# A change to a kernel

A Trainium2 kernel in raw Bass. Each change is traced through the code before it is run; then its result is given, and at the end why.

## The inputs

From the reference program:

~~~python
kernel_name = 'mk_gnn_preln_d2_gnn_r8_1de512'
~~~

The reference program's inputs, by name, type and shape:

~~~text
x: float32 [6250, 64]
src: int32 [200000]
dst: int32 [200000]
edge_type_32: int32 [200000]
edge_weight: float32 [200000]
L0_gnn_weight: float32 [4, 64, 64]
L0_gnn_w_comp: float32 [32, 4]
L0_gnn_bias: float32 [64]
L1_gnn_W1_l: float32 [64, 32]
L1_gnn_b1: float32 [32]
L1_gnn_W1_r: float32 [64, 32]
L1_gnn_W2_l: float32 [32, 64]
L1_gnn_b2: float32 [64]
L1_gnn_W2_r: float32 [32, 64]
~~~

## The kernel

This version passes the check below. Parts that the changes do not touch are left out, as marked.

~~~python
from contextlib import ExitStack
import concourse.bass as bass
from concourse import mybir
def gnn_kernel(nc, x, src, dst, etype, weight_e, w_basis, w_comp, bias,
               w1_l, b1, w1_r, w2_l, b2, w2_r, out):
    f32, bf16, i32, u32 = mybir.dt.float32, mybir.dt.bfloat16, mybir.dt.int32, mybir.dt.uint32
    f16, f8 = mybir.dt.float16, mybir.dt.float8e4
    ALU, ACT, AX = mybir.AluOpType, mybir.ActivationFunctionType, mybir.AxisListType.X
    P = 128
    N, D = x.shape
    E = src.shape[0]
    NB, NR = w_basis.shape[0], w_comp.shape[0]
    HID = w1_l.shape[1]
    EPS = 1e-5
    TPG = 4
    WIN = 24
    U = 8
    SUB = 128
    BLK = -(-E // (P * SUB))
    FULL_T = E // SUB
    REST = E - FULL_T * SUB
    GROUPS = -(-(-(-E // SUB)) // (TPG * U)) * U
    STEPS = GROUPS // U
    GB = P // TPG
    GALL = BLK * GB
    TALL = BLK * P
    NBLK = -(-N // P)
# ... lines 28 to 33 stand in the diff
    XH = (XN + 2) // 2
    ST = U * TPG
    PAD = 1_000_000
    WD = 8
    WCOL = WD * NBLK
    WVIS = 3
    WPS = 2 * U
    NW = WPS * STEPS
    WP, WC = 112, NW // 112
    HW = WPS // 2
    HDST = HW * WD
    HALVES = 2 * STEPS
    EXACT = 16
    CH = 8
    FULLC = HALVES // CH
    RESTH = HALVES - FULLC * CH
    NBUF = 3
    TRIPS = FULLC // NBUF
    H3W = 3 * HID + 1
    STEPS_A = 4
    PERIODS = STEPS // STEPS_A
    SRC_A = 4
    RING = 6
    HIDB = 8
    UNITS = [(NBLK - 1, 1)] + [(NBLK - 1 - HIDB * e, HIDB) for e in range(1, (NBLK - 1) // HIDB + 1)]
    LOAD_AT, MULT_AT, ADD_AT = 1, 4, 6
    PAIRS = 2 * PERIODS - 1
# ... lines 61 to 69 stand in the diff
    tables = [nc.dram_tensor(f"table{k}", (N, D), f32).ap() for k in range(3)]
    meta_dram = nc.dram_tensor("meta_dram", (2, GALL), i32).ap()
    tiles_dram = nc.dram_tensor("tiles_dram", (2, TALL), f32).ap()
    keys_dram = nc.dram_tensor("keys_dram", (TALL, SUB * 2), f32).ap()
    start_dram = nc.dram_tensor("start_dram", (NW,), i32).ap()
    types_dram = nc.dram_tensor("types_dram", ((STEPS + 2) * ST * SUB,), i32).ap()
    a_dram = nc.dram_tensor("a_dram", (HALVES + 3, P, NBLK * HDST // 2), bf16).ap()
    with ExitStack() as ctx:
        def sb(name, shape, dt):
            return ctx.enter_context(nc.sbuf_tensor(name, shape, dt))
        def sem(name):
            return ctx.enter_context(nc.semaphore(name))
# ... lines 82 to 99 left out
        types = sb("types", [P, U * SUB], i32)
        types_hot = sb("types_hot", [P, U * SUB], bf16)
# ... lines 102 to 108 left out
        arena_win = sb("arena_win", [P, NW + WVIS * (P + WCOL) + WCOL // 2], f32)
# ... lines 110 to 120 left out
        a_half = edge_rows_f[:, :, :, :].rearrange("p a b e -> p (a b e)")[:, 0:NBLK * HDST // 2].bitcast(f8).rearrange(
            "p (h b d) -> p h b d", h=2, b=NBLK)
        above_sum = sb("above_sum", [P, NW], f32)
        base_bc = above_sum[:, 0:GALL].bitcast(i32)
        neg_exact = sb("neg_exact", [P, 1], f32)
        faults = sb("faults", [P, 8], f32)
        fault_i = sb("fault_i", [1, 1], i32)
        ones = sb("ones", [P, 1], f32)
        from_parts = sb("from_parts", [H3W, HID + 1], f32)
# ... lines 130 to 140 left out
        wts = sb("wts", [P, 2, TPG, NB, WIN], f32)
        x_rel = sb("x_rel", [P, TPG], f32)
        x_hot = sb("x_hot", [P, TPG, WIN], f32)
        x_wts = sb("x_wts", [P, TPG, NB, WIN], f32)
        acc = sb("acc", [P, 2, ACCW], f32)
# ... lines 146 to 152 left out
        rows_flat = rows[:, :, :, :].rearrange("p u t d -> p (u t d)")
# ... lines 154 to 162 left out
        parts1 = parts_all[:, 2:NBLK + 2, :]
        parts_use = arena_rows[:, NBLK * D + PW_A:NBLK * D + PW_A + SRC_A * H3W // 2].bitcast(bf16).rearrange(
            "p (b c) -> p b c", c=H3W)
        sums_a = arena_coef[0:H3W, 0:NBLK * P]
        sums_st = acc[:, 1, 0:NBUF * 512].rearrange("p (n c) -> p n c", n=NBUF)
        hid_t = acc[0:HID, 1, NBUF * 512:(NBUF + 2) * 512]
        hid_at = (NBUF + 2) * 512
        hid_c, rest_c = (acc[:, 1, hid_at + n * HIDB * HID:hid_at + (n + 1) * HIDB * HID].rearrange(
            "p (q c) -> p q c", c=HID) for n in range(2))
        parts_at = hid_at + 2 * HIDB * HID
        parts2 = acc[:, 1, parts_at:parts_at + PW].bitcast(bf16)[:, 0:NBLK * H3W].rearrange(
            "p (b c) -> p b c", c=H3W)
        node_rows_a = sb("node_rows_a", [P, XN + 2, D], f32)
        xa = node_rows_a[:, 0:NBLK, :]
# ... lines 177 to 184 stand in the diff
        xc = sb("xc", [P, NBLK, D], f32)
        right1 = xc[:, 0:NBLK, 0:HID]
# ... lines 187 to 203 left out
        recip_cnt = sb("recip_cnt", [P, NBLK], f32)
        basis_sb = sb("basis_sb", [P, 2, D], f32)
        w1_sb = sb("w1_sb", [D, 2 * HID], f32)
        w2l_sb = sb("w2l_sb", [H3W, D], f32)
        w2r_sb = sb("w2r_sb", [HID, D], f32)
# ... lines 209 to 214 stand in the diff
        iota_near = ps[:, 2, 2 * ST * NB + P:2 * ST * NB + P + WIN]
        iota_l = ps[:, 2, 2 * ST * NB:2 * ST * NB + P]
# ... lines 217 to 226 left out
        types_loaded = sem("types_loaded")
# ... lines 228 to 255 left out
        coef_done = sem("coef_done")
# ... lines 257 to 260 left out
        idx_ready = sem("idx_ready")
        idx_ready_sage = sem("idx_ready_sage")
        gathers_begun = sem("gathers_begun")
        gathered = [sem(f"gathered{u}") for u in range(U)]
        onehot_ready = sem("onehot_ready")
        wts_ready = sem("wts_ready")
        mm_done = sem("mm_done")
# ... lines 268 to 277 left out
        win_read = sem("win_read")
        copies_begun = sem("copies_begun")
        pe_waited = sem("pe_waited")
        a_stored = [sem(f"a_stored{h}") for h in range(2)]
# ... lines 282 to 294 left out
        faults_mm = sem("faults_mm")
        faults_in = sem("faults_in")
        fault_known = sem("fault_known")
        a_loaded = [sem(f"a_loaded{b}") for b in range(NBUF)]
# ... lines 299 to 304 stand in the diff
        rest_mm = sem("rest_mm")
        rest_copied = sem("rest_copied")
        nodes_done = sem("nodes_done")
        chunk_step = sem("chunk_step")
        recip_begun = sem("recip_begun")
        sums_mm = sem("sums_mm")
        hid_ready = sem("hid_ready")
        hid_tr = sem("hid_tr")
# ... lines 313 to 315 left out
        out_mm = sem("out_mm")
# ... lines 317 to 335 left out
        def fixed(n):
            return lambda k, c=0: n * k + c
        def pair(q):
            return q % 2 == 0, q // 2
        def pair_needs(q):
            upper, j = pair(q)
# ... lines 342 to 348 stand in the diff
            upper, j = pair(q)
            if q >= PAIRS:
                return q - PAIRS, SRC_A * PERIODS - 2, 3
            c, g = (j, t - 1) if upper else (t - 1, j)
# ... lines 353 to 358 stand in the diff
            full = FULL_T // P
            for dram, tile, s in ((dst, dst_rows, s_dst), (src, src_rows, s_src), (weight_e, wgt_rows, s_wgt)):
                if s is s_wgt:
                    sp.wait_ge(s_src, 48)
                sp.dma_start(tile[:, 0:full, :],
                             dram[0:full * P * SUB].rearrange("(b p e) -> p b e", p=P, e=SUB)).then_inc(s, 16)
                left = FULL_T - full * P
                sp.dma_start(tile[0:left, full, :],
                             dram[full * P * SUB:FULL_T * SUB].rearrange("(p e) -> p e", e=SUB)).then_inc(s, 16)
                sp.dma_start(tile[left:left + 1, full, 0:REST],
                             dram[FULL_T * SUB:E].rearrange("(p e) -> p e", p=1)).then_inc(s, 16)
# ... lines 370 to 374 left out
            def load_types(first_tile):
                rows_t = types_dram[bass.ds(first_tile * SUB, ST * SUB)].rearrange(
                    "(a g t e) -> a t g e", a=1, t=TPG, e=SUB)
                for t in range(TPG):
                    sp.dma_start(types[t * NR:(t + 1) * NR, :].rearrange("p (g e) -> p g e", e=SUB),
                                 rows_t[:, t, :, :].to_broadcast([NR, U, SUB])).then_inc(types_loaded, 16)
# ... lines 381 to 417 left out
            def load_keys(it, s):
                sp.wait_ge(hots_ready, it(WPS, s + 1))
                first = sp.snap(regs[s], min_val=0, max_val=FULL_T * SUB + SUB)
# ... lines 421 to 426 left out
            def step(it, last=False):
# ... lines 428 to 430 left out
                sp.wait_ge(win_read, it(WPS, 2))
# ... lines 432 to 437 left out
                sp.wait_ge(win_read, it(WPS, HW + 2))
# ... lines 439 to 444 left out
            with sp.Fori(0, PERIODS) as t:
                for r in range(STEPS_A):
                    step(in_period(t, r))
# ... lines 448 to 469 stand in the diff
                             ).then_inc(a_loaded[buf], 16)
            sp.wait_ge(fault_known, 1)
            fault = sp.value_load(fault_i[0:1, 0:1], min_val=0, max_val=1)
            with sp.If(fault < 1):
                sp.wait_ge(idx_ready, GROUPS + U)
                for h in range(2):
                    sp.wait_ge(a_stored[h], 16 * (STEPS + 1 + h))
# ... lines 477 to 497 stand in the diff
        @block.gpsimd
        def _(pool):
# ... lines 500 to 503 left out
            pool.iota(nodes_i[:, :], [[P, STEPS - 2]], base=P, channel_multiplier=0).then_inc(pool_consts, 1)
# ... lines 505 to 508 left out
            pool.iota(wbase_i[:, :], [[WCOL, NW]], base=0, channel_multiplier=0).then_inc(pool_consts, 1)
# ... lines 510 to 512 left out
            pool.memset(from_parts[:, :], 0.0).then_inc(pool_consts, 1)
# ... lines 514 to 516 left out
            for n, (base, wide) in enumerate(((0, HID + 1), (-(HID + 1), HID), (-(2 * HID + 1), HID))):
                if n:
                    pool.wait_ge(from_parts_step, n)
                ins = pool.affine_select(out=from_parts[:, 0:wide], in_=from_parts[:, 0:wide],
                                         compare_op=ALU.not_equal, fill=1.0, base=base,
                                         pattern=[[-1, wide]], channel_multiplier=1)
                ins.then_inc(from_parts_step if n < 2 else pool_consts, 1)
            pool.memset(faults[:, :], 0.0).then_inc(pool_consts, 1)
# ... lines 525 to 535 stand in the diff
                    ).then_inc(gathered[u], 16)
            def gathers(k, ready):
                with pool.Fori(0, STEPS) as it:
# ... lines 539 to 544 left out
            for c in range(WC):
                pool.indirect_dma_start(
                    key_rows[:, c, :], None, keys_dram,
                    bass.IndirectOffsetOnAxis(ap=tile_cnt_i[0:WP, c:c + 1].bitcast(u32), axis=0),
# ... lines 549 to 557 stand in the diff
                for k in (1, 2):
                    pool.wait_ge(table_stored, 32 * k + 32)
                    gathers(k, idx_ready_sage)
            pool.nop()
        @block.scalar
        def _(act):
# ... lines 564 to 572 left out
            for first in (0, HID + 1, 2 * HID + 1):
                act.dma_start(w2l_sb[first:first + HID, :], w2_l).then_inc(s_consts, 16)
# ... lines 575 to 577 left out
            act.sem_inc(win_read, 2)
# ... lines 579 to 616 left out
            tiles = act.alloc_register("act_tiles")
# ... lines 618 to 625 left out
            def load_tile(t, q, tiles_read):
                upper, j = pair(q)
                group = t - 1 if isinstance(t, int) else act.snap(period, min_val=0, max_val=PERIODS - 2)
                if q == 0:
                    act.wait_ge(tile_mm, tiles_read)
                    act.sem_inc(copies_begun, 1)
                    act.wait_ge(parts_ready, t * STEPS_A + 1)
                    act.activation(parts_use[:, :, :], parts_all[:, bass.ds(group * SRC_A, SRC_A), :],
                                   ACT.Copy).then_inc(parts_use_ready, 1)
                    act.wait_ge(a_stored[0], t * (16 * STEPS_A) + 16)
                    act.sem_inc(copies_begun, 1)
                    act.wait_ge(a_stored[1], t * (16 * STEPS_A) + 32)
                    act.sem_inc(copies_begun, 1)
                else:
                    act.wait_ge(tile_mm, tiles_read)
                    act.sem_inc(copies_begun, 1)
                words, row = SRC_A * HDST // 2, NBLK * HDST // 2
                if upper:
                    at = group * words + ((j * CH + 1) * P * row - HDST)
                    skip = 0
                else:
                    skip = HDST if j == 0 else 0
                    at = group * (CH * P * row) + (P * row + j * words - HDST + skip)
                from_dram = a_flat[bass.ds(at, CH * P * row)].rearrange(
                    "(h p n) -> p h n", h=CH, p=P)[:, :, 0:words - skip]
                into = ring[q % RING].bitcast(bf16)[:, :, skip:words]
                act.dma_start(into, from_dram).then_inc(tile_loaded[q % RING], 16)
# ... lines 653 to 670 left out
            def blk_transposed(i, j):
                act.wait_ge(blk_tr, i(1, 1))
                act.activation(blk_t[:, j, :], blk_banks[j][1][0:D, 0:P], ACT.Copy).then_inc(blk_t_ready, 1)
# ... lines 674 to 679 left out
            def step(it, t, r):
                for u in range(U):
# ... lines 682 to 690 left out
                    for j in range(2):
                        s = 2 * u + j
                        act.wait_ge(win_mm, it(WPS, s + 3))
                        if s % HW == 0:
                            act.wait_ge(a_stored[s // HW], it(16, 16))
# ... lines 696 to 699 left out
                        act.wait_ge(win_read, it(WPS, s + 2))
                        act.activation(above[:, :], win, ACT.Relu, bias=neg_exact[:, 0:1],
                                       accum_out=above_sum[:, bass.ds(it(WPS, s), 1)]).then_inc(win_read, 1)
                    act.wait_ge(mm_done, it(U, U + u + 1))
# ... lines 704 to 707 left out
            with act.Fori(0, PERIODS) as t:
                for r in range(STEPS_A):
                    step(in_period(t, r), t, r)
# ... lines 711 to 720 stand in the diff
            def copy_hidden(e, w):
                act.wait_ge(hid_tr, e + 1)
                for q in range(0, w, 4):
                    wide = min(w - q, 4) * P
                    act.activation(hid_t[:, q * P:q * P + wide], ps[0:HID, 5 if q == 0 else NBUF, 0:wide],
                                   ACT.Copy).then_inc(hid_t_ready, 1)
            def store_out(f):
                act.wait_ge(out_ready, f + 1)
                first, last = f * 4, min(f * 4 + 4, NBLK)
                if last < NBLK:
                    act.dma_start(out[first * P:last * P, :].rearrange("(b p) d -> p b d", p=P),
                                  g_rows[:, first:last, :]).then_inc(s_out, 16)
# ... lines 733 to 743 stand in the diff
                    copy_sums(f + 1, f % NBUF if f < FULLC else NBUF, f % NBUF, 512 if f < FULLC else RESTH * HDST)
# ... lines 745 to 748 left out
                act.wait_ge(s_out, 16 * (FULLC + 1))
            with act.Else():
                act.wait_ge(var_ready, 2)
                act.activation(stat[:, 3, 0:NBLK], stat[:, 2, 0:NBLK], ACT.Sqrt).then_inc(std_ready, 1)
                for k in (1, 2):
# ... lines 754 to 756 left out
                    with act.Fori(0, STEPS) as it:
                        for u in range(U):
                            act.wait_ge(mm_done, it * U + (GROUPS * k + u + 1))
# ... lines 760 to 766 left out
        def _(dve):
            def chain(step, base=0):
                done = [0]
                def link(ins):
                    done[0] += 1
                    ins.then_inc(step, 1)
                    dve.wait_ge(step, base + done[0])
# ... lines 774 to 802 left out
            last = dst_rows_f[:, BLK - 1, :]
# ... lines 804 to 952 left out
            def blk_layer(n, i, j, b):
                if n == 0:
                    dve.wait_ge(blk_mm, i(1, 1))
                    dve.tensor_tensor(blk_rows[:, j, :], blk_banks[j][0][:, 0:D], bias_bc[:, :],
                                      ALU.add).then_inc(blk_step[j], 1)
                else:
                    dve.wait_ge(x_loaded[j], 16 if j else i(16, 16))
                    dve.wait_ge(blk_step[j], blk_done(i, j, 1))
                    dve.scalar_tensor_tensor(out=xb[:, b, :].rearrange("p a d -> p (a d)"), in0=blk_rows[:, j, :],
                                             scalar=0.0, in1=blk_x[:, j, :], op0=ALU.max, op1=ALU.add
                                             ).then_inc(blk_x_ready, 1)
# ... lines 964 to 1041 left out
            def add_last(q):
                n = tiles_before(PERIODS) + q
                if q >= IN_LOOP:
                    dve.wait_ge(tile_added, n + 1)
                add_tile(PERIODS, q, n + 2, LAST_BANKS[q % 2])
            def aggregate(k):
# ... lines 1048 to 1059 left out
                def step(it, t, r):
                    dve.load(regs[0:U], meta[0:1, 0, bass.ds(it(U), U)])
                    dve.load(regs[U:2 * U], meta[0:1, 1, bass.ds(it(U), U)])
                    for u in range(U):
# ... lines 1064 to 1081 left out
                        with dve.If(extra > 0):
                            dve.reg_mov(x_base, regs[u])
                            with dve.Fori(0, extra) as j:
# ... lines 1085 to 1097 left out
                                into = acc[0:parts, 0:nb,
# ... lines 1099 to 1137 left out
                add_sums(1, dve.snap(prev, min_val=0, max_val=N - 1), fixed(STEPS), 0)
                dve.wait_ge(psum_free, (GROUPS + 1) * (k + 1) + 1)
                dve.nop().then_inc(sums_ready, 1)
# ... lines 1141 to 1176 stand in the diff
                return v.unsqueeze(2).to_broadcast([P, NBLK, w])
            def per_feature(v, w):
                return v.unsqueeze(1).to_broadcast([P, NBLK, w])
            def transposed(n, p, into):
                for q in range(-(-NBLK // 4)):
                    w = min(4, NBLK - 4 * q) * P
                    dve.wait_ge(node_mm, n + q + 1)
                    dve.tensor_copy(into[:, q * 512:q * 512 + w], ps[0:p, q % 8, 0:w]).then_inc(ps_read, 1)
            NQ = -(-NBLK // 4)
            xb_v, g_v, xc_v = xb[:, :, :], g_rows, xc[:, 0:NBLK, :]
            def general():
# ... lines 1188 to 1193 left out
                dve.nop().then_inc(node_in, 1)
# ... lines 1195 to 1210 left out
                hid = g_v[:, :, 0:HID]
# ... lines 1212 to 1214 left out
                dve.nop().then_inc(table_rows_ready, 1)
                dve.nop().then_inc(node_in, 1)
# ... lines 1217 to 1219 left out
                dve.nop().then_inc(node_in, 1)
                dve.wait_ge(node_mm, 4 + 2 * NQ)
                link(dve.tensor_tensor(xb_v, xb_v, banks(D), ALU.add))
                link(dve.tensor_tensor(xb_v, xb_v, per_feature(b2_bc[:, :], D), ALU.add))
                aggregate(2)
                dve.wait_ge(node_mm, 5 + 2 * NQ)
                link(dve.tensor_tensor(g_v, banks(D), per_node(recip_cnt[:, :], D), ALU.mult))
# ... lines 1227 to 1233 stand in the diff
                link(dve.tensor_scalar(rc.unsqueeze(2), sums[:, :, HID:HID + 1], 1.0, None, ALU.max))
                dve.sem_inc(recip_begun, 1)
                link(dve.reciprocal(rc, rc))
                link(dve.tensor_tensor(hid, sums[:, :, 0:HID], rc.unsqueeze(2).to_broadcast([P, w, HID]), ALU.mult))
                link(dve.tensor_tensor(hid, hid, right1[:, blk0:blk0 + w, :], ALU.add))
                dve.tensor_scalar(hid, hid, 0.0, None, ALU.max).then_inc(hid_ready, 1)
# ... lines 1240 to 1247 left out
                dve.nop().then_inc(parts2_ready, 1)
            def add_root(e, link):
                blk0, w = UNITS[e]
# ... lines 1251 to 1253 left out
                dve.tensor_tensor(nodes, nodes, b2_bc[:, :].unsqueeze(1).to_broadcast([P, w, D]),
                                  ALU.add).then_inc(nodes_done, 1)
            def output(e, blk0, w):
                res = g_rows[:, blk0:blk0 + w, :]
                dve.wait_ge(out_mm, e + 1)
                dve.tensor_tensor(res, ps[:, 4, 0:w * D].rearrange("p (q c) -> p q c", c=D),
                                  recip_cnt[:, blk0:blk0 + w].unsqueeze(2).to_broadcast([P, w, D]),
                                  ALU.mult).then_inc(out_step, 1)
                dve.wait_ge(out_step, e + 1)
# ... lines 1263 to 1269 stand in the diff
                add_root(len(UNITS) - 1, link)
                dve.wait_ge(nodes_done, len(UNITS))
# ... lines 1272 to 1278 stand in the diff
                dense()
            dve.nop()
        @block.tensor
        def _(pe):
            pe.sem_inc(mm_done, U)
            pe.sem_inc(tile_mm, 1)
# ... lines 1285 to 1341 left out
            def blk_transpose(i, j):
                pe.wait_ge(blk_normed, i(1, 1))
                pe.sem_inc(pe_waited, 1)
                pe.transpose(blk_banks[j][1][0:D, 0:P], blk_rows[:, j, :], ident[:, :]).then_inc(blk_tr, 1)
            def blk_times_w1(i, j):
                pe.wait_ge(blk_t_ready, i(1, 1))
                pe.matmul(blk_banks[j][0][:, D:2 * D], blk_t[:, j, :], w1_sb[:, :],
                          start=True, stop=True).then_inc(blk_w1_mm, 1)
            tiles = pe.alloc_register("pe_tiles")
# ... lines 1351 to 1354 left out
            def multiply_tile(t, q, loaded, added, bank):
                upper, j = pair(q)
# ... lines 1357 to 1364 stand in the diff
                if q >= PAIRS:
                    tile_parts = [parts1[:, b, :] for b in range(SRC_A * PERIODS - 2, NBLK)]
                elif upper:
                    tile_parts = [parts_use[:, n, :] for n in range(SRC_A)]
                else:
                    tile_parts = [parts_all[:, SRC_A * j + n, :] for n in range(SRC_A)]
                for n in range(2 if not upper and j == 0 and q < PAIRS else 0, len(tile_parts)):
                    ins = pe.matmul(ps[0:H3W, bank, 0:512], tile_parts[n],
                                    tile[:, :, n * HDST:(n + 1) * HDST],
                                    start=n == (2 if not upper and j == 0 and q < PAIRS else 0),
                                    stop=n == len(tile_parts) - 1)
                ins.then_inc(tile_mm, 1)
            def multiply_tile_of(t, q):
                with pe.If(t > pair_needs(q)):
                    pe.reg_add(loads[q % RING], loads[q % RING], 16)
                    multiply_tile(t, q, pe.snap(loads[q % RING]), pe.snap(tiles) + 1, 7)
# ... lines 1381 to 1387 stand in the diff
                    for u in range(U):
                        if k == 0 and u == 0 and not isinstance(t, int):
# ... lines 1390 to 1396 stand in the diff
                                products(2, x_hot[:, :, :], x_wts[:, :, :, :], k, u).then_inc(x_mm_done, 1)
                                pe.reg_add(x_seen, x_seen, 1)
                        if k == 0:
# ... lines 1400 to 1406 stand in the diff
                        if k == 0:
                            window(it, u, 1)
# ... lines 1409 to 1448 left out
            def dense(f, blocks, lo, hi):
                buf, bank, halves = f % NBUF, f % NBUF if f < FULLC else NBUF, CH if f < FULLC else RESTH
                if lo == 0:
                    pe.wait_ge(a_loaded[buf], 16 * (f // NBUF + 1))
# ... lines 1453 to 1455 left out
                for q in range(lo, hi):
                    b = blocks[q]
                    ins = pe.matmul(ps[0:H3W, bank, 0:halves * HDST], parts2[:, b, :],
                                    a_buf[buf][:, 0:halves, b * HDST:(b + 1) * HDST],
# ... lines 1460 to 1473 stand in the diff
                    ins = pe.transpose(ps[0:HID, 5 if q < 4 else NBUF, q % 4 * P:(q % 4 + 1) * P], hid_c[:, q, :],
                                       ident[:, :])
                ins.then_inc(hid_tr, 1)
            def times_w2r(e):
                pe.wait_ge(hid_t_ready, sum(-(-w // 4) for _, w in UNITS[:e + 1]))
                pe.sem_inc(pe_waited, 1)
# ... lines 1480 to 1484 left out
                ins.then_inc(root_mm, 1)
            def sums_out(f):
# ... lines 1487 to 1493 stand in the diff
                    pe.wait_ge(parts2_ready, e + 2)
# ... lines 1495 to 1523 stand in the diff
                begin_outputs(len(UNITS) - 1)
                for f in range(2, FULLC + 1):
# ... lines 1526 to 1534 left out
            pe.wait_ge(s_consts, CONST_DMAS)
# ... lines 1536 to 1547 stand in the diff
                pe.wait_ge(sums_ready, 1)
# ... lines 1549 to 1585 left out
~~~

## The check

Each version is built for the chip and then run in the instruction-level simulator with its race detector on. The run must end, and the outputs must be finite and agree with the reference within bounds. A version can fail by a data race, a semaphore race, a deadlock, NaN or inf, wrong values, a read of memory that it has not written, or a refusal by the build. The simulator fills memory that was never written with NaN and refuses most reads of bytes that still belong to an earlier tile.

## Change 1, to the kernel above

~~~diff
--- before.py
+++ after.py
@@ -28,6 +28,7 @@
     NREST = N - (NBLK - 1) * P
     ACCW = NBLK * P + WIN
     XMAX = -(-N // WIN)
+    PAD_TILES = [max(0, min(TPG, GROUPS * TPG - (U - 1 - u) * TPG - -(-E // SUB))) for u in range(U)]
     XN = N // P
     XREST = N - XN * P
     KEYS_AFTER = 2
@@ -61,9 +62,12 @@
     IN_LOOP = 2 * (U - 2)
     LOADED_IN_LOOP = 2 * (U - 1)
     TILES_LAST = PAIRS + FULLC
-    AHEAD = IN_LOOP + 3
-    LOADED_AHEAD = AHEAD + RING
+    SPARE = 3
+    IN_RING = IN_LOOP + RING
+    LAST_BLOCKS = NBLK - (SRC_A * PERIODS - 2)
     LAST_BANKS = (7, 5)
+    SUM_BANKS = (4, 7)
+    BEFORE_W1 = IN_LOOP + 5
     assert XN + 1 == NBLK and 0 < XREST < P and NR * TPG == P and D == 64 and WP * WC == NW and NW * WD == NBLK * P
     assert CH * HDST == 512 and TRIPS * NBUF == FULLC and RESTH > 0
     assert STEPS == PERIODS * STEPS_A + 1 and PERIODS == FULLC and RESTH == 2 and NBLK == SRC_A * PERIODS + 1
@@ -177,8 +181,6 @@
         g_rows = node_rows_a[:, 0:NBLK, :]
         ring = [node_rows_a[:, :, :].rearrange("p j d -> p (j d)")[:, n * 512:(n + 1) * 512].bitcast(f8).rearrange(
             "p (h n) -> p h n", h=CH) for n in range(RING)]
-        last_tiles = [acc[:, 0, n * 512:(n + 1) * 512].bitcast(f8).rearrange("p (h n) -> p h n", h=CH)
-                      for n in range(FULLC)]
         NT = FULL_T + 1
         tile_rows = node_rows_a[0:1, :, :].rearrange("p j d -> p (j d)")[:, 0:2 * NT].rearrange(
             "p (k t) -> p k t", k=2)
@@ -209,6 +211,16 @@
         bias_bc = sb("bias_bc", [P, D], f32)
         b1_bc = sb("b1_bc", [P, HID], f32)
         b2_bc = sb("b2_bc", [P, D], f32)
+        spare_tiles = [flat[:, n * 512:(n + 1) * 512].bitcast(f8).rearrange("p (h n) -> p h n", h=CH)
+                       for flat, n in ((types[:, :], 0), (types[:, :], 1), (types_hot[:, :].bitcast(f32), 0))]
+        LAST_WORDS = CH * LAST_BLOCKS * HDST // 4
+        last_homes = [rows_flat, wts[:, :, :, :, :].rearrange("p j t b w -> p (j t b w)"),
+                      x_wts[:, :, :, :].rearrange("p t b w -> p (t b w)"),
+                      arena_win[:, NW:NW + WVIS * (P + WCOL)]]
+        last_tiles = [home[:, n * LAST_WORDS:(n + 1) * LAST_WORDS].bitcast(f8).rearrange("p (h n) -> p h n", h=CH)
+                      for home, room in zip(last_homes, (5, 2, 1, 4)) for n in range(room)]
+        FROM_ROWS = 8
+        assert len(last_tiles) == FULLC
         ps = ctx.enter_context(nc.psum_tensor("ps", [P, 8, 512], f32))
         blk_banks = [(ps[:, 6, :], ps[:, 6, P:2 * P]), (ps[:, 0, :], ps[:, 1, :])]
         coef = ps[:, 2, ST * NB:2 * ST * NB].rearrange("p (t b) -> p t b", b=NB)
@@ -299,6 +311,7 @@
         parts_ready = sem("parts_ready")
         parts_use_ready = sem("parts_use_ready")
         tile_loaded = [sem(f"tile_loaded{n}") for n in range(RING)]
+        spare_loaded = [sem(f"spare_loaded{n}") for n in range(SPARE)]
         last_loaded = [sem(f"last_loaded{n}") for n in range(FULLC)]
         tile_mm = sem("tile_mm")
         tile_added = sem("tile_added")
@@ -342,7 +355,12 @@
             return j if upper else j + 1
         def tiles_before(t):
             return (t - 1) * (t - 1)
+        def ring_place(q):
+            return q if q < IN_RING else q - SPARE
+        def spare_place(q):
+            return q - IN_RING if IN_RING <= q < IN_RING + SPARE else None
         def ring_loads(q):
+            q = ring_place(q)
             earlier = sum(1 for t in range(1, PERIODS) for n in range(2 * t - 1) if n % RING == q % RING)
             return 16 * (earlier + q // RING + 1)
         def tile_source(t, q):
@@ -353,6 +371,13 @@
             first, blocks = (SRC_A * g - 2, SRC_A)
             return c, first, blocks
         CONST_DMAS = 16 * (NB + 6 + 3)
+        LAST_BY_ACT = 6
+        def load_last(eng, c):
+            words = LAST_BLOCKS * HDST // 2
+            first = (SRC_A * PERIODS - 2) * HDST // 2
+            eng.dma_start(last_tiles[c].bitcast(bf16),
+                          a_dram[c * CH + 1:(c + 1) * CH + 1, :, first:first + words].rearrange("h p n -> p h n")
+                          ).then_inc(last_loaded[c], 16)
         @block.sync
         def _(sp):
             sp.wait_ge(s_pad, 3)
@@ -448,22 +473,30 @@
             step(fixed(STEPS - 1), True)
             def load_tile(q):
                 c, first, blocks = tile_source(PERIODS, q)
-                if q < PAIRS:
-                    sp.wait_ge(tile_mm, tiles_before(PERIODS) + q - RING + 2)
-                    into, loaded = ring[q % RING], tile_loaded[q % RING]
+                if spare_place(q) is not None:
+                    into, loaded = spare_tiles[spare_place(q)], spare_loaded[spare_place(q)]
                 else:
-                    into, loaded = last_tiles[q - PAIRS], last_loaded[q - PAIRS]
+                    place = ring_place(q)
+                    sp.wait_ge(tile_mm, tiles_before(PERIODS) + place - RING + 2)
+                    into, loaded = ring[place % RING], tile_loaded[place % RING]
                 sp.dma_start(into.bitcast(bf16)[:, :, 0:blocks * HDST // 2],
                              a_dram[c * CH + 1:(c + 1) * CH + 1, :,
                                     first * HDST // 2:(first + blocks) * HDST // 2].rearrange("h p n -> p h n")
                              ).then_inc(loaded, 16)
             sp.wait_ge(a_stored[1], 16 * (STEPS + 1))
-            for q in range(LOADED_IN_LOOP, IN_LOOP + RING):
+            sp.wait_ge(types_loaded, (STEPS + 1) * (16 * TPG))
+            sp.wait_ge(coef_done, STEPS)
+            for q in range(IN_RING, IN_RING + SPARE):
+                load_tile(q)
+            for q in range(LOADED_IN_LOOP, IN_RING):
                 load_tile(q)
             sp.wait_ge(win_read, STEPS * WPS + 2)
             store_half(HALVES, 1)
-            for q in range(IN_LOOP + RING, LOADED_AHEAD):
+            sp.wait_ge(mm_done, GROUPS + U)
+            for q in range(IN_RING + SPARE, PAIRS):
                 load_tile(q)
+            for c in range(LAST_BY_ACT, FULLC):
+                load_last(sp, c)
             def load_matrix(chunk, buf, halves=CH):
                 sp.dma_start(a_buf[buf][:, 0:halves, :].bitcast(bf16),
                              a_dram[chunk * CH + 1:chunk * CH + 1 + halves, :, :].rearrange("h p n -> p h n")
@@ -477,21 +510,15 @@
                 sp.wait_ge(coef_done, STEPS)
                 sp.wait_ge(mm_done, GROUPS + U)
                 sp.wait_ge(blk_summed, STEPS + 2)
-                for q in range(PAIRS, TILES_LAST):
-                    load_tile(q)
-                for q in range(LOADED_AHEAD, PAIRS):
-                    load_tile(q)
                 for f in range(FULLC + 1):
-                    if f == 1:
-                        sp.wait_ge(tile_mm, tiles_before(PERIODS) + TILES_LAST + 1)
                     if f == 2:
                         sp.wait_ge(sums_mm, len(UNITS))
                     if f >= NBUF:
                         sp.wait_ge(conv_mm, f - NBUF + 1)
                     load_matrix(f, f % NBUF, CH if f < FULLC else RESTH)
             with sp.Else():
-                for q in range(AHEAD, LOADED_AHEAD):
-                    sp.wait_ge(tile_loaded[q % RING], ring_loads(q))
+                sp.wait_ge(tile_added, tiles_before(PERIODS) + TILES_LAST + 1)
+                sp.wait_ge(rest_mm, 1)
                 sp.dma_start(xb[:, 0:NBLK - 1, :], node_rows(x, 0, NBLK - 1)).then_inc(s_xb, 16)
                 sp.dma_start(xb[0:NREST, NBLK - 1, :], x[(NBLK - 1) * P:N, :]).then_inc(s_xb, 16)
             sp.nop()
@@ -525,11 +552,11 @@
             pool.memset(acc[:, 1, :], 0.0).then_inc(pool_consts, 1)
             pool.wait_ge(table_stored, 32)
             pool.wait_ge(tiles_stored, 32)
-            def gather_group(k, ready, it, u):
+            def gather_group(k, ready, it, u, tiles=TPG):
                 pool.wait_ge(ready, it * U + (GROUPS * max(k - 1, 0) + u + 1))
                 pool.wait_ge(mm_done, it * U + (GROUPS * k + u + 1))
                 pool.sem_inc(gathers_begun, 1)
-                for t in range(TPG):
+                for t in range(tiles):
                     pool.indirect_dma_start(
                         rows[:, u, t, :], None, tables[k],
                         bass.IndirectOffsetOnAxis(ap=idx[:, u, t:t + 1].bitcast(u32), axis=0),
@@ -549,9 +576,12 @@
                 ).then_inc(key_rows_in, 16)
             for u in range(KEYS_AFTER, U):
                 gather_group(0, idx_ready, 0, u)
-            with pool.Fori(1, STEPS) as it:
+            with pool.Fori(1, STEPS - 1) as it:
                 for u in range(U):
                     gather_group(0, idx_ready, it, u)
+            for u in range(U):
+                if PAD_TILES[u] < TPG:
+                    gather_group(0, idx_ready, STEPS - 1, u, TPG - PAD_TILES[u])
             pool.wait_ge(fault_known, 1)
             fault = pool.value_load(fault_i[0:1, 0:1], min_val=0, max_val=1)
             with pool.If(fault > 0):
@@ -711,10 +741,21 @@
                 act.reg_mov(period, period_next)
                 act.reg_add(period_next, period_next, 1)
             step(fixed(STEPS - 1), PERIODS, 0)
+            act.wait_ge(a_stored[0], 16 * STEPS)
+            act.wait_ge(a_stored[1], 16 * (STEPS + 1))
+            for c in range(2):
+                load_last(act, c)
             for j in range(2):
                 blk_deviation(fixed(STEPS + j), j, slice(NBLK - 2 + j, NBLK - 1 + j))
+            for j in range(2):
+                blk_transposed(fixed(STEPS + j), j)
+            for c in range(2, LAST_BY_ACT):
+                load_last(act, c)
             act.wait_ge(fault_known, 1)
             fault = act.value_load(fault_i[0:1, 0:1], min_val=0, max_val=1)
+            act.wait_ge(rest_mm, 1)
+            act.activation(sums_a[:, FULLC * 512:NBLK * P], ps[0:H3W, NBUF, 0:RESTH * HDST],
+                           ACT.Copy).then_inc(rest_copied, 1)
             def copy_sums(n, bank, stage, wide):
                 act.wait_ge(conv_mm, n)
                 act.activation(sums_st[0:H3W, stage, 0:wide], ps[0:H3W, bank, 0:wide], ACT.Copy).then_inc(conv_read, 1)
@@ -733,11 +774,6 @@
                 else:
                     act.dma_start(out[(NBLK - 1) * P:N, :], g_rows[0:NREST, NBLK - 1, :]).then_inc(s_out, 16)
             with act.If(fault < 1):
-                for j in range(2):
-                    blk_transposed(fixed(STEPS + j), j)
-                act.wait_ge(rest_mm, 1)
-                act.activation(sums_a[:, FULLC * 512:NBLK * P], ps[0:H3W, NBUF, 0:RESTH * HDST],
-                               ACT.Copy).then_inc(rest_copied, 1)
                 for e, (_, w) in enumerate(UNITS):
                     copy_hidden(e, w)
                 for f in range(FULLC + 1):
@@ -1141,36 +1177,35 @@
                 if k == 0:
                     for j in range(2):
                         blk_sums(fixed(STEPS + j), j, slice((NBLK - 2 + j) * P, (NBLK - 1 + j) * P), GROUPS + 2)
-                    dve.wait_ge(win_read, NW + 2)
-                    link(dve.tensor_reduce(faults[:, 1:2], above_sum[:, :], axis=AX, op=ALU.add))
-                    link(dve.tensor_reduce(faults[:, 7:8], faults[:, 0:6], axis=AX, op=ALU.add))
-                    dve.nop().then_inc(faults_in, 1)
                     for q in range(IN_LOOP - 2, IN_LOOP):
-                        add_last(q)
-                    last = [(fixed(STEPS + j), j, slice(NBLK - 2 + j, NBLK - 1 + j)) for j in range(2)]
-                    for n in range(2):
-                        for at in last:
-                            blk_layer(n, *at)
-                    dve.wait_ge(faults_mm, 1)
-                    link(dve.tensor_scalar(faults[0:1, 6:7], ps[0:1, 2, 0:1], 1.0, None, ALU.min))
-                    link(dve.tensor_copy(fault_i[:, :], faults[0:1, 6:7]))
-                    dve.nop().then_inc(fault_known, 1)
-                    for q in range(IN_LOOP, AHEAD):
                         add_last(q)
             def last_blocks():
                 last = [(fixed(STEPS + j), j, slice(NBLK - 2 + j, NBLK - 1 + j)) for j in range(2)]
+                for n in range(2):
+                    for at in last:
+                        blk_layer(n, *at)
+                dve.wait_ge(win_read, NW + 2)
+                link(dve.tensor_reduce(faults[:, 1:2], above_sum[:, :], axis=AX, op=ALU.add))
+                link(dve.tensor_reduce(faults[:, 7:8], faults[:, 0:6], axis=AX, op=ALU.add))
+                dve.nop().then_inc(faults_in, 1)
                 for at in last:
                     blk_norm(*at)
-                for q in range(AHEAD, AHEAD + 3):
+                for q in range(IN_LOOP, BEFORE_W1):
                     add_last(q)
+                dve.wait_ge(faults_mm, 1)
+                link(dve.tensor_scalar(faults[0:1, 6:7], ps[0:1, 2, 0:1], 1.0, None, ALU.min))
+                link(dve.tensor_copy(fault_i[:, :], faults[0:1, 6:7]))
+                dve.nop().then_inc(fault_known, 1)
                 for n in range(6):
                     for at in last:
                         blk_split(n, *at)
-                for q in range(AHEAD + 3, PAIRS):
+                for q in range(BEFORE_W1, PAIRS):
                     add_last(q)
                 dve.wait_ge(parts_ready, STEPS + 3)
+                fault = dve.value_load(fault_i[0:1, 0:1], min_val=0, max_val=1)
                 for q in range(PAIRS, TILES_LAST):
                     add_last(q)
+                return fault
             def banks(width, p=P):
                 return ps[0:p, 0:-(-NBLK // 8), :].rearrange("p k (b d) -> p (k b) d", d=D)[:, 0:NBLK, 0:width]
             def per_node(v, w):
@@ -1227,7 +1262,7 @@
                 link(dve.tensor_tensor(g_v, g_v, xb_v, ALU.add))
                 dve.nop().then_inc(table_rows_ready, 1)
             def hidden(e, blk0, w, link):
-                sums = ps[:, 4, 0:w * D].rearrange("p (q c) -> p q c", c=D)
+                sums = ps[:, SUM_BANKS[e % 2], 0:w * D].rearrange("p (q c) -> p q c", c=D)
                 hid, rest, rc = hid_c[:, 0:w, :], rest_c[:, 0:w, :], recip_cnt[:, blk0:blk0 + w]
                 hi, mid_, lo = (parts2[:, blk0:blk0 + w, a:a + HID] for a in (0, HID + 1, 2 * HID + 1))
                 dve.wait_ge(sums_mm, e + 1)
@@ -1263,7 +1298,6 @@
                 dve.tensor_tensor(res, res, xb[:, blk0:blk0 + w, :], ALU.add).then_inc(out_ready, 1)
             def dense():
                 dve.memset(parts2[:, :, HID:HID + 1], 1.0).then_inc(parts2_ready, 1)
-                last_blocks()
                 link = chain(chunk_step)
                 for e, (blk0, w) in enumerate(UNITS):
                     hidden(e, blk0, w, link)
@@ -1272,7 +1306,7 @@
                 for f in range(FULLC + 1):
                     output(f, f * 4, min(4, NBLK - f * 4))
             aggregate(0)
-            fault = dve.value_load(fault_i[0:1, 0:1], min_val=0, max_val=1)
+            fault = last_blocks()
             with dve.If(fault > 0):
                 general()
             with dve.Else():
@@ -1357,8 +1391,15 @@
                 if q == 0:
                     pe.wait_ge(parts_use_ready, t)
                     pe.sem_inc(pe_waited, 1)
-                tile = ring[q % RING] if q < PAIRS else last_tiles[q - PAIRS]
-                pe.wait_ge(tile_loaded[q % RING] if q < PAIRS else last_loaded[q - PAIRS], loaded)
+                if q >= PAIRS:
+                    tile, arrived = last_tiles[q - PAIRS], last_loaded[q - PAIRS]
+                elif isinstance(t, int) and spare_place(q) is not None:
+                    tile, arrived = spare_tiles[spare_place(q)], spare_loaded[spare_place(q)]
+                elif isinstance(t, int):
+                    tile, arrived = ring[ring_place(q) % RING], tile_loaded[ring_place(q) % RING]
+                else:
+                    tile, arrived = ring[q % RING], tile_loaded[q % RING]
+                pe.wait_ge(arrived, loaded)
                 pe.sem_inc(pe_waited, 1)
                 pe.wait_ge(tile_added, added)
                 pe.sem_inc(pe_waited, 1)
@@ -1381,7 +1422,11 @@
                     pe.reg_add(tiles, tiles, 1)
             def multiply_last(q):
                 n = tiles_before(PERIODS) + q
-                multiply_tile(PERIODS, q, ring_loads(q) if q < PAIRS else 16, n if q else n + 1, LAST_BANKS[q % 2])
+                once = q >= PAIRS or spare_place(q) is not None
+                multiply_tile(PERIODS, q, 16 if once else ring_loads(q), n if q else n + 1, LAST_BANKS[q % 2])
+            def rows_in(it, k, u, last):
+                skipped = PAD_TILES[u] if last or k else 0
+                return it(16 * TPG, 16 * (TPG * (STEPS * k + 1) - skipped))
             def aggregate(k):
                 def step(it, t, r):
                     pe.load(regs, meta[0:1, 1, bass.ds(it(U), U)])
@@ -1390,7 +1435,7 @@
                             type_rows(it(1, 2), it(1, 1))
                         extra = pe.snap(regs[u], min_val=0, max_val=XMAX - 1)
                         with pe.If(extra > 0):
-                            pe.wait_ge(gathered[u], it(16 * TPG, 16 * TPG * (STEPS * k + 1)))
+                            pe.wait_ge(gathered[u], rows_in(it, k, u, isinstance(t, int)))
                             pe.sem_inc(pe_waited, 1)
                             with pe.Fori(0, extra):
                                 pe.wait_ge(x_wts_ready, pe.snap(x_seen) + 1)
@@ -1400,7 +1445,7 @@
                             window(it, u, 0)
                             if isinstance(t, int) and u > 1:
                                 multiply_last(2 * (u - 2))
-                        pe.wait_ge(gathered[u], it(16 * TPG, 16 * TPG * (STEPS * k + 1)))
+                        pe.wait_ge(gathered[u], rows_in(it, k, u, isinstance(t, int)))
                         pe.wait_ge(wts_ready, it(U, u + GROUPS * k + 1))
                         pe.wait_ge(psum_free, it(U, u + (GROUPS + 1) * k + 1))
                         products(u % 2, hot[:, u % 2, :, :], wts[:, u % 2, :, :, :], k, u).then_inc(mm_done, 1)
@@ -1460,14 +1505,14 @@
                                     start=q == 0, stop=q == NBLK - 1)
                 if hi == NBLK:
                     ins.then_inc(conv_mm, 1)
-            def times(done, sums, w, weights, wide):
+            def times(done, sums, w, weights, wide, bank):
                 for q in range(w):
-                    ins = pe.matmul(ps[:, 4, q * D:q * D + wide], sums[0:H3W, q * P:(q + 1) * P], weights,
+                    ins = pe.matmul(ps[:, bank, q * D:q * D + wide], sums[0:H3W, q * P:(q + 1) * P], weights,
                                     start=True, stop=True)
                 ins.then_inc(done, 1)
             def sums_hidden(e):
                 blk0, w = UNITS[e]
-                times(sums_mm, sums_a[:, blk0 * P:(blk0 + w) * P], w, from_parts[:, :], HID + 1)
+                times(sums_mm, sums_a[:, blk0 * P:(blk0 + w) * P], w, from_parts[:, :], HID + 1, SUM_BANKS[e % 2])
             def transpose_hidden(e):
                 pe.wait_ge(hid_ready, e + 1)
                 for q in range(UNITS[e][1]):
@@ -1487,7 +1532,7 @@
                 pe.wait_ge(conv_read, f + (NBUF + 1))
                 if f:
                     pe.wait_ge(out_ready, f)
-                times(out_mm, sums_st[:, f % NBUF, :], min(4, NBLK - 4 * f), w2l_sb[:, :], D)
+                times(out_mm, sums_st[:, f % NBUF, :], min(4, NBLK - 4 * f), w2l_sb[:, :], D, 4)
             def sage_dense():
                 order = [b for blk0, w in UNITS for b in range(blk0, blk0 + w)]
                 def begin_outputs(e):
@@ -1495,29 +1540,10 @@
                     lo = sum(w for _, w in UNITS[:e])
                     for f in range(2):
                         dense(f, order, lo, lo + UNITS[e][1])
-                for j in range(2):
-                    blk_transpose(fixed(STEPS + j), j)
-                for q in range(AHEAD, AHEAD + 3):
-                    multiply_last(q)
-                for j in range(2):
-                    blk_times_w1(fixed(STEPS + j), j)
-                for q in range(AHEAD + 3, PAIRS):
-                    multiply_last(q)
-                for b in range(NBLK):
-                    if b == NBLK - 2:
-                        pe.wait_ge(parts_ready, STEPS + 3)
-                    ins = pe.matmul(ps[0:H3W, NBUF, 0:RESTH * HDST], parts1[:, b, :], a_half[:, :, b, :],
-                                    start=b == 0, stop=b == NBLK - 1)
-                ins.then_inc(rest_mm, 1)
-                for q in range(PAIRS, TILES_LAST):
-                    multiply_last(q)
-                pe.wait_ge(rest_copied, 1)
-                pe.wait_ge(tile_added, tiles_before(PERIODS) + TILES_LAST + 1)
-                sums_hidden(0)
                 for e in range(len(UNITS)):
                     transpose_hidden(e)
-                    if e + 1 < len(UNITS):
-                        sums_hidden(e + 1)
+                    if e + 2 < len(UNITS):
+                        sums_hidden(e + 2)
                     if e:
                         begin_outputs(e - 1)
                     times_w2r(e)
@@ -1536,12 +1562,33 @@
             aggregate(0)
             for j in range(2):
                 blk_products(fixed(STEPS + j), j)
+            for q in range(IN_LOOP, IN_LOOP + 2):
+                multiply_last(q)
+            for j in range(2):
+                blk_transpose(fixed(STEPS + j), j)
+            multiply_last(IN_LOOP + 2)
             pe.wait_ge(faults_in, 1)
             pe.matmul(ps[0:1, 2, 0:1], faults[:, 7:8], ones[:, :], start=True, stop=True).then_inc(faults_mm, 1)
+            for q in range(IN_LOOP + 3, BEFORE_W1):
+                multiply_last(q)
+            for j in range(2):
+                blk_times_w1(fixed(STEPS + j), j)
+            for q in range(BEFORE_W1, PAIRS):
+                multiply_last(q)
             pe.wait_ge(win_read, NW + 2)
             pe.sem_inc(pe_waited, 1)
-            for q in range(IN_LOOP, AHEAD):
+            for b in range(NBLK):
+                if b == NBLK - 2:
+                    pe.wait_ge(parts_ready, STEPS + 3)
+                ins = pe.matmul(ps[0:H3W, NBUF, 0:RESTH * HDST], parts1[:, b, :], a_half[:, :, b, :],
+                                start=b == 0, stop=b == NBLK - 1)
+            ins.then_inc(rest_mm, 1)
+            for q in range(PAIRS, TILES_LAST):
                 multiply_last(q)
+            pe.wait_ge(rest_copied, 1)
+            pe.wait_ge(tile_added, tiles_before(PERIODS) + TILES_LAST + 1)
+            for e in range(2):
+                sums_hidden(e)
             pe.wait_ge(fault_known, 1)
             fault = pe.value_load(fault_i[0:1, 0:1], min_val=0, max_val=1)
             def general():
~~~

### Trace

**Step 1: hunks in order.**
- Constants: `PAD_TILES`; `SPARE`, `IN_RING`, `LAST_BLOCKS`, `SUM_BANKS`, `BEFORE_W1` replace `AHEAD`, `LOADED_AHEAD`.
- `last_tiles` leaves `acc[:, 0]` for `rows_flat`, `wts`, `x_wts`, `arena_win`; `spare_tiles` lie on `types`, `types_hot`.
- New semaphores `spare_loaded`; helpers `ring_place`, `spare_place`, `load_last`.
- SP: spare loads, late ring loads, `load_last` 6 to 11; the `f == 1` wait removed; Else waits changed.
- Pool: pad tiles of the final step not gathered.
- Act: `load_last` 0 to 5; transposes and rest copy precede the If.
- DVE: `last_blocks` precedes the If and now holds the fault test.
- DVE/PE: unit sums alternate banks 4 and 7.
- PE: `rows_in` counts; dense prologue moved before the fault load.

**Step 2: numbers.** The assert `len(last_tiles) == FULLC` gives 5+2+1+4 = 12. So PERIODS = 12, STEPS = 49, NBLK = 49, GROUPS = 392, HALVES = 98, PAIRS = 23, IN_LOOP = 12, IN_RING = 18, TILES_LAST = 35, BEFORE_W1 = 17, LAST_BLOCKS = 3 and `tiles_before(12)` = 121. This agrees with NW = 784 = 112·7 and 784·8 = 49·128.

**Step 3: do the new homes fit?** LAST_WORDS = 8·3·64/4 = 384. `wts` is 2·4·NB·24, and `basis_sb [P, 2, D]` suggests NB = 4, hence 768 words: two tiles exactly. `x_wts` is 384, one tile. The window part is 3·(128+392) = 1560 against 1536. `rows` as [P, 8, 4, 64] fp32 is 2048 against 1920. Each tile views as [P, 8, 192] f8 or [P, 8, 96] bf16; `first` = 46·32 = 1472 and 1472+96 = 1568 is the row's end. The shapes match.

**Step 4: may Act write `rows` and `wts` while PE reads them?** Act's last step ends with `act.wait_ge(mm_done, it(U, U + u + 1))`, which for it = 48, u = 7 is 400. The initial 8 plus 392 products give exactly 400, and the x products come earlier on PE, whose matmuls complete in program order. Tiles 0 to 4 (`rows`) and 5 (`wts`) follow. Completed gathers are covered because PE waited `gathered` first. SP's tiles 6 to 11 follow `mm_done >= GROUPS + U`, also 400, and `win_read >= 786`, which follows the last window's matmul. That closes the reuse, for DVE's writes too, since PE waited for them.

**Step 5: is the DRAM data there?** Act waits `a_stored[0]` 784 and `a_stored[1]` 800. `load_tile` with t = 12 gives 12·64+16 = 784 and 12·64+32 = 800, the same thresholds. The 51st store on `a_stored[1]` is `store_half(HALVES, 1)`, issued after SP itself saw 800, so later increments cannot stand in for earlier ones.

**Step 6: spare tiles.** Tiles 18, 19, 20 go into `types` and `types_hot`, 512 words each (`types` is 1024 words, `types_hot` 1024 bf16). `coef_done >= 49` follows PE's last use of `types_hot`. `types_loaded >= 50·64` covers one unused prefetch if there are 50 loads. The calls of `load_types` are left out; `type_rows(it(1, 2), it(1, 1))` over it 0 to 47 runs to 49 uses and fits a prefetch one further. The number of loads stays unseen.

**Step 7: ring order.** q = 14 waits `tile_mm` 121+14−4 = 131 = 1+121+9, so q = 8 has left ring slot 2. q = 17 waits 134, q = 11 done. q = 21 has place 18, slot 0, and waits 135: q = 12 done. q = 22 waits 136: q = 13 done. `ring_loads` uses the same place, so q = 21 expects the fourth load of slot 0 in this period (0, 6, 12, 18). Counts and occupants agree.

**Step 8: can the reordered engines deadlock?** PE's wait for tile q needs tiles up to q−2 added.
- DVE adds 10 and 11, then does the layers, raises `faults_in`, norms, and adds 12 to 16.
- PE does 12 and 13, transposes after the norms, does 14 once 12 is added, then the fault matmul, 15 and 16.
- DVE's add of 16 needs nothing later. `faults_mm` is issued before 15.
- PE's W1 products need Act's `blk_transposed`, which now stands before Act's fault wait. `blk_split` follows, then adds 17 to 22.
- The rest matmul needs `parts_ready` 52, due after `blk_split`. Act's rest copy needs `fault_known`, set before `blk_split`.

No cycle appears. SP's q = 21 needs only q = 12.

**Step 9: skipped pad gathers.** If E is 200000, there are 1563 tiles and `PAD_TILES` is 1 at u = 6 and 4 at u = 7. PE's final wait for u = 7 is 64·48+0, for u = 6 64·48+48, matching what Pool issues. The pad slots hold step 47's finite rows, not unwritten bytes, and their edges already had to weigh nothing. For k = 1, 2, `skipped` lowers the total once, as it should. No printed wait uses `gathers_begun`.

**Step 10: the removed `f == 1` wait.** `a_buf` is defined in unseen lines. One buffer is 8·49·64 bytes = 6272 words, too large for `rows`, `types` or the ring storage (about 3200 words), while `acc[:, 0]` has 6296. The old wait suits old last tiles in `acc[:, 0]`; they have moved. `blk_summed` still protects the accumulator. `f == 2` keeps `sums_mm >= 7`.

**Step 11: PSUM.** Tiles 12 to 22 use banks 7 and 5, as the last step already did. The `win_read` wait now stands just before the bank 3 matmul; sums in bank 4 come later still. Bank 7 is free at `tile_added >= 157` = 1+121+35. Unit e+2 is issued after `transpose_hidden(e)`, which waits `hid_ready` e+1, after DVE's last read of that bank; the Trainium skill requires such a wait per bank and quadrant. The bank of `times_w2r` is left out. Outputs return to bank 4 after unit 6 is transposed.

**Step 12: names.** `last_blocks` uses `link`; `general` uses it too, and its definition is in left-out lines. `fault_i` is written through `link` before DVE's `value_load`. `sums_a` is complete through `rest_copied` and `tile_added` before `sums_hidden(0)`.

**Step 13: weighing.** No printed line fails. The riskiest new access is `load_last` into `rows` and `wts`, closed by the `mm_done` waits of 400. Residual doubts are the number of type loads, the root bank and the scope of `link`. The forecast is a pass.

Verdict before the run: it passes the check (chance of passing: 77 in 100).

### Result

The version failed with a data race.

~~~text
RaceCondition: Single-core race (core 0)
WRITE(acc) without proper synchronization with prior op READ(acc) which is PE instruction #7560, but this WRITE is only synchronized with PE instructions through #7559.
Prior Instruction I-15169 :  PE Matmult wait:S[hid_ready]>=1 out=[dt.float32@ps_set+2560:[[4096, 32], [1, 128]]] in=[dt.float32@ident_set:[[128, 128], [1, 128]], dt.float32@acc_set+8856:[[12592, 128], [1, 32]]] start_tensor_calc=True stop_tensor_calc=True is_transpose=True tile_size=(128, 32) tile_position=(0, 0)  update:S[hid_tr]++1
Current Instruction I-10613 : DVE TensorTensor wait:S[chunk_step]>=11 out=[dt.float32@acc_set+8856:[[12592, 128], [1, 256]]] in=[dt.float32@ps_set+3584:[[4096, 128], [64, 8], [1, 32]], dt.float32@recip_cnt_set+40:[[49, 128], [1, 8], [0, 32]]] op=AluOpType.mult  update:S[chunk_step]++1
~~~

## Trying a fix

The current instruction is the DVE's `ALU.mult` of unit 1: it reads bank 7 (offset 3584) and `recip_cnt` at block 40, and writes `hid_c` at `acc` word 6296 + 2560 = 8856. The prior instruction is PE's transpose of unit 0, which reads the same words after `hid_ready` 1 and raises `hid_tr`. Before the change, `sums_hidden(e + 1)` followed `transpose_hidden(e)`, so `sums_mm` also reported that `hid_c` was read. The loop `for e in range(2):` and `sums_hidden(e + 2)` issue sums one transpose earlier, and only the PSUM bank was doubled. The DVE must wait for `hid_tr >= e` before it overwrites `hid_c`. Waiting there keeps both sum banks and the early sums; `parts2` uses separate blocks and `rest_c` likely stays on the DVE.

~~~diff
--- before.py
+++ after.py
@@ -1270,4 +1270,6 @@
                 dve.sem_inc(recip_begun, 1)
                 link(dve.reciprocal(rc, rc))
+                if e:
+                    dve.wait_ge(hid_tr, e)
                 link(dve.tensor_tensor(hid, sums[:, :, 0:HID], rc.unsqueeze(2).to_broadcast([P, w, HID]), ALU.mult))
                 link(dve.tensor_tensor(hid, hid, right1[:, blk0:blk0 + w, :], ALU.add))
~~~

`hid_tr` reaches e on the last transpose of unit e-1, and PE matmuls complete in order, so every read of `hid_c` precedes the write. The next increment needs `hid_ready` e+1, which comes after this wait, so the count is safe. The old order already demanded that transpose, so no new cycle arises. The remaining risk is a second fault behind this one: the left-out bank of `times_w2r`, or the buffers of the early matrix loads. Chance of passing: 80 in 100.

The patched version passed the check.

The run confirms that the `hid_tr` wait closes the race and exposes no second fault in the check; the patched version was not run on a chip. It cures the fault without undoing any line of the change. It gives up the overlap of unit e's multiply with the transpose of unit e-1. That `rest_c` stays on the DVE was a guess, marked likely, since the lines that use it are left out; the pass did not test it alone.

## Why change 1 failed

The rule comes from the code and the message: a buffer's reuse by another engine needs a wait that implies that its last reader has finished. Before the change, `dve.wait_ge(sums_mm, e + 1)` gave that proof indirectly, because PE matmuls complete in program order, as the Trainium skill's TensorE page states.

A chip is exposed too: the skill's overview page says that engines run independently and that unsynchronised access to the same memory is a real hazard. How often unit 0 would be spoiled was not run.

The trace in hindsight. Step 11 holds in what it says of the banks but stops short. It took up the two-ahead order, "Unit e+2 is issued after `transpose_hidden(e)`", and used it only for the PSUM banks that `SUM_BANKS[e % 2]` doubles. It showed unit e+2's sums to be ordered, but not unit e+1's DVE writes against transpose e.

The printed code sufficed to raise the doubt: `hid_c[:, 0:w, :]` carries no unit index, and `transpose_hidden` reads the same bytes. The left-out lines 1240 to 1247 come after the write to `hid`, so a wait there could help only for a later unit. Running units 0 and 1 by hand would have shown that no printed wait orders the two.

Step 13 is false where it says "No printed line fails": it named `load_last` as the riskiest new access and missed this one. Step 9's E is marked by its "If", though the printed shape of `src`, `int32 [200000]`, gives it.

To carry over. When a producer is moved further ahead, list every buffer whose reuse was ordered only through that producer's semaphore, not only the buffer that was doubled for the move. For each, check that some wait still implies that the last reader has finished.
